# A change to a kernel

A Trainium2 kernel in raw Bass. Each change is traced through the code before it is run; then its result is given, and at the end why.

## The inputs

From the reference program:

~~~python
kernel_name = 'mk_gnn_preln_d2_gnn_r8_4a5d30'
~~~

The reference program's inputs, by name, type and shape:

~~~text
x: float32 [6250, 256]
src: int32 [106250]
dst: int32 [106250]
edge_attr_4: float32 [106250, 4]
edge_attr_8: float32 [106250, 8]
node_vec1: float32 [6250, 1]
L0_gnn_W_sc0: float32 [64, 64]
L0_gnn_W_sc1: float32 [64, 64]
L0_gnn_W_lin1_0: float32 [64, 64]
L0_gnn_W_lin1_1: float32 [64, 64]
L0_gnn_fc_w0: float32 [8, 64]
L0_gnn_fc_w1: float32 [64, 256]
L0_gnn_W_lin2_0: float32 [128, 64]
L0_gnn_W_lin2_1: float32 [128, 64]
L1_gnn_W0: float32 [256, 256]
L1_gnn_al0: float32 [4, 64]
L1_gnn_ar0: float32 [4, 64]
L1_gnn_b0: float32 [256]
L1_gnn_W1: float32 [256, 256]
L1_gnn_al1: float32 [4, 64]
L1_gnn_ar1: float32 [4, 64]
L1_gnn_b1: float32 [256]
~~~

## The kernel

This version passes the check below. Parts that the changes do not touch are left out, as marked.

~~~python
from contextlib import ExitStack
import concourse.bass as bass
from concourse import mybir
F32 = mybir.dt.float32
I32 = mybir.dt.int32
ACT = mybir.ActivationFunctionType
ALU = mybir.AluOpType
AX = mybir.AxisListType
P = 128
N = 6250
E = 106250
D = 256
MUL = 64
HEADS = 4
HF = D // HEADS
NBAS = 8
RN = 64
G = 8
GE = G * P
NG = -(-E // GE)
NTILES = NG * G
EP = NG * GE
NW = 128
PB = 2 * P
NPB = 2 * -(-(N + NW) // (2 * PB))
NC = NPB * PB
NT = NC // P
SPARE = NC - NW
QV = 2
VP = -(-(NG + NC // NW + 12) // QV)
VT = QV * VP
MIN_QUADS, MAX_QUADS = -(-NG // 4), -(-(NG + N // NW) // 4)
FLAG_COLS = (NG + 1) * GE // P
SCRATCH = 10240 + 256
ZW = D + 2 * HEADS
LOW = -1.0e38
EPS = 1e-5
INV_M = MUL ** -0.5
C_S = 0.3826834261417389
C_X = 0.9238795042037964
OUT_SCALE = C_X * (2 * MUL) ** -0.5 / 4.0 * RN ** -0.5
INV_SQRT3 = 3.0 ** -0.5
NEG_SLOPE = 0.2
class Mem:
    pass
def allocate(nc, ctx, io):
    m = Mem()
    m.io = io
    m.sems = ctx
    def sb(name, shape, dt=F32):
        return ctx.enter_context(nc.sbuf_tensor(name, shape, dt))
    def dram(name, shape, dt=F32):
        return nc.dram_tensor(name, shape, dt, kind="Internal").ap()
    m.h_rows = dram("h_rows", (NC, D))
    m.x_skip = dram("x_skip", (NC, D))
    m.x1_rows = dram("x1_rows", (NC, D))
    m.hT = [dram(f"hT{l}", (NPB, P, 2 * PB)) for l in range(2)]
    m.z_rows = [dram(f"z_rows{l}", (NC, ZW)) for l in range(2)]
    m.den_rows = dram("den_rows", (HEADS, NC))
    m.er_parts = [dram(f"er_parts{l}", (NC, 12), mybir.dt.bfloat16) for l in range(2)]
    m.same_seg = dram("same_seg", ((NG + 1) * GE,))
    m.steps_i = dram("steps_i", (2, VT), I32)
    m.steps_f = dram("steps_f", (1, VT))
    m.nodes = sb("nodes", [P, 5 * NC])
    m.scratch = sb("scratch", [P, SCRATCH])
    m.src = sb("src_sb", [P, NTILES], I32)
    m.dst = sb("dst_sb", [P, NTILES], I32)
    m.sh = sb("sh_sb", [P, NTILES * 4])
    m.base_col = sb("base_col", [P, VT])
    m.tab = sb("tab", [1, 2 * VT + 1], I32)
    m.nsteps = sb("nsteps", [1, 2], I32)
    m.nvec = sb("nvec", [P, 3 * NT])
    m.ident = sb("ident", [P, P])
    m.cols = sb("cols", [P, NW])
    m.fc0 = sb("fc0_sb", [2 * NBAS, P])
    m.fc1 = sb("fc1_sb", [P, 4 * MUL])
    m.lin1 = sb("lin1_sb", [P, 2, 4 * MUL])
    m.lin2 = sb("lin2_sb", [P, 4, P])
    m.wz = [sb(f"wz{l}", [P, 2, ZW]) for l in range(2)]
    m.bias = [sb(f"bias{l}", [P, 2]) for l in range(2)]
    m.headsel = sb("headsel", [HEADS, 2, P])
    m.eps = sb("eps", [P, 1])
    m.carry = sb("carry", [HEADS, 2])
    return m
def table_group(m, v):
    return m.tab[0:1, bass.ds(v, 1)]
def table_base(m, v):
    return m.tab[0:1, bass.ds(v + (VT + 1), 1)]
def load_group(eng, m, v):
    return eng.value_load(table_group(m, v), min_val=0, max_val=NG - 1)
def load_base(eng, m, v):
    return eng.value_load(table_base(m, v), min_val=0, max_val=SPARE)
def load_steps(eng, m):
    return eng.value_load(m.nsteps[0:1, 0:1], min_val=MIN_QUADS, max_val=MAX_QUADS)
def setup_stage(nc, m):
    io = m.io
    with ExitStack() as ctx:
        def sb(name, shape, dt=F32):
            return ctx.enter_context(nc.sbuf_tensor(name, shape, dt))
        def sem(name):
            return m.sems.enter_context(nc.semaphore(name))
        free = [0]
        def part(parts, width, dt=F32):
            a = m.scratch[0:parts, free[0]:free[0] + width]
            free[0] += width
            return a if dt == F32 else a.bitcast(dt)
        ends = part(1, 2 * NG, I32)
        span = part(1, NG, I32)
        span7 = part(1, NG, I32)
        wins = part(1, NG)
        ones_row = part(1, NG)
        incl = part(1, NG)
        rows2 = part(1, 2 * NG)
        total = part(1, 1, I32)
        ones_lhs = part(1, VP)
        vcol = part(VP, QV)
        gcols = part(VP, NG)
# ... lines 118 to 140 left out
        def _(sp):
            sp.dma_start(ends, io["dst_ends"]).then_inc(s_ends, 16)
            sp.dma_start(dst_a, io["dst_line"][0:(NG + 1) * GE].rearrange("(p j) -> p j", p=P)).then_inc(s_dstrows, 16)
            sp.dma_start(dst_b, io["dst_line"][1:(NG + 1) * GE + 1].rearrange("(p j) -> p j", p=P)).then_inc(s_dstrows, 16)
            sp.dma_start(m.src[:, :], io["src_t"]).then_inc(s_edges, 16)
            sp.dma_start(m.dst[:, :], io["dst_t"]).then_inc(s_edges, 16)
            sp.dma_start(m.sh[:, :], io["sh_t"]).then_inc(s_edges, 16)
            sp.wait_ge(s_zero, 1)
            todo = [(m.nvec[:, 0:NT], io["nvec_t"]),
                    (m.fc0[0:NBAS, 0:RN], io["fc_w0"]), (m.fc0[NBAS:2 * NBAS, RN:2 * RN], io["fc_w0"]),
                    (m.fc1[0:RN, :], io["fc_w1"]), (m.fc1[RN:2 * RN, :], io["fc_w1"])]
            for c in range(2):
                for half in range(2):
                    rows = slice(half * MUL, half * MUL + MUL)
                    at = half * MUL
                    scalar_part = c == 0 and half == 0
                    todo.append((m.lin1[rows, c, at:at + MUL], io["W_lin1_0" if scalar_part else "W_lin1_1"]))
                    todo.append((m.lin1[rows, c, 2 * MUL + at:2 * MUL + at + MUL],
                                 io["W_sc0" if scalar_part else "W_sc1"]))
            lo, hi = slice(0, MUL), slice(MUL, 2 * MUL)
# ... lines 161 to 169 left out
            for dst, src in todo:
                sp.dma_start(dst, src).then_inc(s_w, 16)
# ... lines 172 to 175 left out
            for q in range(QV):
                at = slice(q * VP, (q + 1) * VP)
# ... lines 178 to 185 left out
            sp.dma_start(m.base_col[:, :], m.steps_f[0, :].partition_broadcast(P)).then_inc(s_tabback, 16)
# ... lines 187 to 190 left out
        def _(pool):
# ... lines 192 to 199 left out
            nc.gpsimd.iota(m.cols[:], [[1, NW]], base=0, channel_multiplier=0, allow_small_or_imprecise_dtypes=True)
# ... lines 201 to 209 left out
        def _(dve):
# ... lines 211 to 225 left out
            done(V.tensor_tensor(span, ends[:, NG:2 * NG], ends[:, 0:NG], ALU.subtract))
            done(V.tensor_scalar(span7, span, NW.bit_length() - 1, None, ALU.arith_shift_right))
            done(V.tensor_scalar(wins, span7, 1.0, None, ALU.add))
            done(V.tensor_tensor_scan(incl, ones_row, wins, 0.0, ALU.mult, ALU.add))
            done(V.tensor_tensor(rows2[:, 0:NG], incl, wins, ALU.subtract))
            done(V.scalar_tensor_tensor(rows2[:, NG:2 * NG], rows2[:, 0:NG], -float(NW), ends[:, 0:NG],
                                        ALU.mult, ALU.add))
            marks["rows"] = count[0]
# ... lines 234 to 238 left out
            for q in range(QV):
# ... lines 240 to 244 left out
                done(V.scalar_tensor_tensor(h, gcols, c[:, 1:2], ps_rows[:, NG:2 * NG], ALU.is_equal, ALU.mult))
                done(V.tensor_reduce(c[:, 2:3], h, AX.X, ALU.add))
                done(V.scalar_tensor_tensor(c[:, 3:4], vcol[:, q:q + 1], float(NW), c[:, 2:3], ALU.mult, ALU.add))
# ... lines 248 to 255 left out
            assert (marks["rows"], marks["table"], marks["flags"]) == (ROWS_DONE, TABLE_DONE, FLAGS_DONE), marks
# ... lines 257 to 260 left out
            V.tensor_scalar(m.lin2[0:MUL, 2, 0:MUL], m.lin2[0:MUL, 2, 0:MUL], INV_SQRT3, None, ALU.mult)
            for l in range(2):
                for k in range(2):
                    a = att[:, (2 * l + k) * D:(2 * l + k + 1) * D].rearrange("p (o d) -> p o d", o=1)
                    w = att_w.rearrange("p (c d) -> p c d", c=2)
                    done(V.tensor_tensor(w, m.wz[l][:, :, 0:D], a.broadcast_to([P, 2, D]), ALU.mult))
# ... lines 267 to 293 left out
def rows_of(t, n):
    return t[bass.ds(n * PB, PB), :].rearrange("(t p) d -> p t d", p=P)
# ... lines 296 to 299 left out
def node_buffers(m, tag):
# ... lines 301 to 311 left out
    b.rows = part(2 * ZW)
# ... lines 313 to 326 left out
        ins = V.bn_stats(b.stat[u][:, 6 * t:6 * t + 6], x[:, t, :])
# ... lines 328 to 330 left out
        ins = V.bn_aggr(b.mv[u][:, 2 * t:2 * t + 2], b.stat[u][:, 6 * t:6 * t + 6])
# ... lines 332 to 342 left out
def input_stage(nc, m):
    V = nc.vector
    with ExitStack() as ctx:
        def sem(name):
            return m.sems.enter_context(nc.semaphore("in_" + name))
        def ps(name, cols):
            return ctx.enter_context(nc.psum_tensor("in_" + name, [P, cols], F32))
# ... lines 350 to 353 left out
        s_go, s_bn, s_mv, s_sd, s_rs, s_nm, s_h, s_pT, s_hT, s_pO, s_rows, s_skip = [
            sem(n) for n in ("go", "bn", "mv", "sd", "rs", "nm", "h", "pT", "hT", "pO", "rows", "skip")]
# ... lines 356 to 360 left out
        def _(sp):
# ... lines 362 to 367 left out
            def store(n, r):
                u = r % 2
                sp.wait_ge(s_rows, n + 1)
                sp.dma_start(rows_of(m.h_rows, n), tile(b.rows[u])).then_inc(st_rows[u], 16)
# ... lines 372 to 384 left out
        def _(dve):
# ... lines 386 to 390 left out
            def skip(n, r):
# ... lines 392 to 395 left out
                for t in range(2):
                    zc = m.nvec[:, bass.ds(n * 2 + (2 * NT + t), 1)]
                    V.scalar_tensor_tensor(sk[:, t, 0:MUL], pO[u][t][:, D:D + MUL], zc, sk[:, t, 0:MUL],
                                           ALU.mult, ALU.add)
                    ins = V.scalar_tensor_tensor(
                        sk[:, t, MUL:D].rearrange("p (v c) -> p v c", c=3),
                        pO[u][t][:, D + MUL:2 * D].rearrange("p (c v) -> p v c", c=3), zc,
                        sk[:, t, MUL:D].rearrange("p (v c) -> p v c", c=3), ALU.mult, ALU.add)
# ... lines 404 to 406 left out
        def _(act):
            def sd(n, r):
                deviation(nc, act, m, b, r % 2, n, s_mv, s_sd)
            def hidden(n, r):
# ... lines 411 to 413 left out
                for t in range(2):
                    nc.scalar.activation(h[:, t, 0:MUL], x[:, t, 0:MUL], ACT.Relu,
                                         bias=b.nm[u][:, t:t + 1], scale=b.rs[u][:, t:t + 1])
                    ins = nc.scalar.activation(h[:, t, MUL:D].rearrange("p (c v) -> p v c", c=3),
                                               x[:, t, MUL:D].rearrange("p (v c) -> p v c", c=3), ACT.Relu,
                                               bias=b.nm[u][:, t:t + 1], scale=b.rs[u][:, t:t + 1])
                ins.then_inc(s_h, 1)
            def copy_hT(n, r):
                act.wait_ge(s_pT, n + 1)
                wait_slot(act, s_pO, n, 2)
                nc.scalar.copy(b.hT[r % 2], pT[r % 2][:]).then_inc(s_hT, 1)
            def rows(n, r):
# ... lines 426 to 428 left out
                for t in range(2):
                    zs = m.nvec[:, bass.ds(n * 2 + (NT + t), 1)]
                    ins = nc.scalar.activation(tile(b.rows[u])[:, t, :], pO[u][t][:, 0:D], ACT.Copy, scale=zs)
                ins.then_inc(s_rows, 1)
            in_order(act, (0, hidden), (-1, sd), (1, copy_hT), (2, rows))
# ... lines 434 to 437 left out
                h = tile(b.h[u])
                pe.wait_ge(s_h, n + 1)
                for c in range(2):
                    for t in range(2):
                        ins = nc.tensor.transpose(pT[u][:, c * PB + t * P:c * PB + (t + 1) * P],
                                                  h[:, t, c * P:(c + 1) * P], m.ident[:])
                ins.then_inc(s_pT, 1)
            def products(n, r):
                u = r % 2
                pe.wait_ge(s_hT, n + 1)
                wait_slot(pe, s_rows, n, 2)
                for t in range(2):
                    for c in range(2):
                        out = pO[u][t][:, :].rearrange("p (k f) -> p k f", k=2)[:, :, c * P:(c + 1) * P]
                        ins = nc.tensor.matmul(out, b.hT[u][:, c * PB + t * P:c * PB + (t + 1) * P],
                                               m.lin1[:, c, :], start=(c == 0), stop=True, skip_group_check=True)
                ins.then_inc(s_pO, 1)
            in_order(pe, (0, transposes), (1, products))
def conv_edge_stage(nc, m):
    V = nc.vector
    with ExitStack() as ctx:
        def sem(name):
            return m.sems.enter_context(nc.semaphore("ce_" + name))
        free, free_nodes = [0], [4 * NC]
        def part(width, parts=P, slots=2):
            a = [m.scratch[0:parts, free[0] + u * width:free[0] + (u + 1) * width] for u in range(slots)]
            free[0] += slots * width
            assert free[0] <= SCRATCH
            return a
        def nodes_part(width, slots):
            a = [m.nodes[:, free_nodes[0] + u * width:free_nodes[0] + (u + 1) * width] for u in range(slots)]
            free_nodes[0] += slots * width
            assert free_nodes[0] <= 5 * NC
            return a
        xg = part(G * D)
        hot = part(4 * NW)
        hidT = part(GE // 2)
        ea8 = part(GE // 2, 2 * NBAS, 1)[0]
        msg = nodes_part(2 * 12 * MUL, 4)
        sh = part(4 * G)
        idx = ctx.enter_context(nc.sbuf_tensor("ce_idx", [P, 2, G], I32))
        rel = ctx.enter_context(nc.sbuf_tensor("ce_rel", [P, 2, G], F32))
        ps_w = [ctx.enter_context(nc.psum_tensor(f"ce_w{j}", [P, 2, 4, MUL], F32)) for j in range(4)]
        ps_hid = ctx.enter_context(nc.psum_tensor("ce_hid", [P, GE // 2], F32))
        ps_sum = [ctx.enter_context(nc.psum_tensor(f"ce_sum{u}", [P, 4, NW], F32)) for u in range(2)]
        ea8_in = sem("ea8_in")
        got = [sem(f"gathered{u}") for u in range(2)]
        sp_done, sh_ready, idx_ready, pool_go, hid_ps, hid_ready, w_ready, rel_ready = [
            sem(n) for n in ("sp_done", "sh_ready", "idx_ready", "pool_go", "hid_ps", "hid_ready", "w_ready", "rel_ready")]
        hot_ready = sem("hot_ready")
        d_raw = sem("d_raw")
        d_scaled = sem("d_scaled")
        d_two = sem("d_two")
        d_ready = sem("d_ready")
        msg_ready = sem("msg_ready")
        scaled = sem("scaled")
        pair_summed = sem("pair_summed")
        added = sem("added")
        block = ctx.enter_context(nc.Block())
        def blocks_of(a):
            return a.rearrange("p (t b f) -> p t b f", t=2, b=12)
        def harmonic(g, k, c):
            return m.sh[:, bass.ds(g * (4 * G) + (4 * k + c), 1)]
        @block.sync
        def _(sp):
            def load(v):
                g = load_group(sp, m, v)
                sp.dma_start(ea8, m.io["ea8_t"][bass.ds(g * 2 * NBAS, 2 * NBAS), :]).then_inc(ea8_in, 16)
            quads = load_steps(sp, m)
            load(0)
            with sp.Fori(0, quads * 2) as half:
                for u in range(2):
                    sp.wait_ge(hid_ps, half * 2 + (u + 1))
                    load(half * 2 + (u + 1))
            sp.wait_ge(ea8_in, quads * 64 + 16).then_inc(sp_done, 1)
        @block.scalar
        def _(act):
            quads = load_steps(act, m)
            def stage_idx(v, u):
                g = load_group(act, m, v)
                nc.scalar.copy(idx[:, u, :], m.src[:, bass.ds(g * G, G)]).then_inc(idx_ready, 1)
            def stage_sh(v, u):
                g = load_group(act, m, v)
                nc.scalar.copy(sh[u], m.sh[:, bass.ds(g * (4 * G), 4 * G)]).then_inc(sh_ready, 1)
            def silu(v, u):
                act.wait_ge(hid_ps, v + 1)
                nc.scalar.activation(hidT[u], ps_hid[:, :], ACT.Silu, scale=NBAS ** -0.5).then_inc(hid_ready, 1)
            def scale(v, j, g):
# ... lines 526 to 535 stand in the diff
            stage_sh(0, 0)
            silu(0, 0)
            with act.Fori(0, quads * 2) as half:
                for u in range(2):
                    v = half * 2 + u
                    g = load_group(act, m, v)
                    for j in range(4):
                        scale(v, j, g)
                        if j == 0:
                            silu(v + 1, 1 - u)
                        if j == 1:
                            stage_sh(v + 1, 1 - u)
                    stage_idx(v + 2, u)
        @block.gpsimd
        def _(pool):
            quads = load_steps(pool, m)
            with pool.Fori(0, quads * 2) as half:
                for u in range(2):
                    pool.wait_ge(idx_ready, half * 2 + (u + 1)).then_inc(pool_go, 1)
                    for k in range(G):
                        nc.gpsimd.indirect_dma_start(
                            xg[u][:, k * D:(k + 1) * D], None, m.h_rows,
                            bass.IndirectOffsetOnAxis(ap=idx[:, u, k:k + 1], axis=0)).then_inc(got[u], 16)
        @block.tensor
        def _(pe):
            quads = load_steps(pe, m)
            def hidden(v):
                pe.wait_ge(ea8_in, v * 16 + 16)
                nc.tensor.matmul(ps_hid[:, :], m.fc0[:, :], ea8, start=True, stop=True).then_inc(hid_ps, 1)
            def weights(v, u, j):
# ... lines 566 to 575 stand in the diff
                pe.wait_ge(d_ready, v * 4 + (j + 1))
                if j % 2 == 0:
                    pe.wait_ge(hot_ready, v * 2 + (j // 2 + 1))
                if j == 0:
                    pe.wait_ge(added, v + 1)
                for t in range(2):
                    at = 2 * (j % 2) + t
                    for c in range(4):
                        blocks = blocks_of(msg[j])[:, t, 2 * c:2 * c + 2, :].rearrange("p b f -> p (b f)")
                        ins = nc.tensor.matmul(ps_sum[u][:, c, :], blocks, hot[j // 2][:, at * NW:(at + 1) * NW],
                                               start=(j == 0 and t == 0 and c == 0), stop=(j == 3 and t == 1),
                                               skip_group_check=True)
                ins.then_inc(pair_summed, 1)
            pe.sem_inc(pair_summed, 4)
            hidden(0)
            weights(0, 0, 0)
            weights(0, 0, 1)
            with pe.Fori(0, quads * 2) as half:
                for u in range(2):
                    v = half * 2 + u
                    for j in range(4):
                        if j < 2:
                            weights(v, u, j + 2)
                        else:
                            weights(v + 1, 1 - u, j - 2)
                        if j == 0:
                            hidden(v + 1)
                        sums(v, u, j)
        @block.vector
# ... lines 605 to 611 stand in the diff
                w = ps_w[j]
                n = v * 4 + j
                dve.wait_ge(pair_summed, n + 1)
                dve.wait_ge(w_ready, n + 1)
                if j == 0:
                    dve.wait_ge(got[u], (v - u) * 64 + 16 * G)
                    dve.wait_ge(sh_ready, v + 1)
                V.tensor_tensor(d, w[:, :, 3:4, :].broadcast_to([P, 2, 3, MUL]), h1, ALU.mult).then_inc(d_raw, 1)
# ... lines 620 to 626 stand in the diff
                dve.wait_ge(d_scaled, v * 4 + (j + 1))
                V.tensor_tensor(out[:, :, 9, :], out[:, :, 9, :], out[:, :, 10, :], ALU.add).then_inc(d_two, 1)
                if between is not None:
                    between()
                dve.wait_ge(d_two, v * 4 + (j + 1))
                V.tensor_tensor(out[:, :, 4, :], out[:, :, 9, :], out[:, :, 11, :], ALU.add).then_inc(d_ready, 1)
            def relative(v, u):
                g = load_group(dve, m, v)
                V.tensor_scalar(rel[:, u, :], m.dst[:, bass.ds(g * G, G)], m.base_col[:, bass.ds(v, 1)], None,
                                ALU.subtract).then_inc(rel_ready, 1)
# ... lines 637 to 646 stand in the diff
                dve.wait_ge(added, v + 2)
                cols = m.nodes[:, 0:4 * NC].rearrange("p (c n) -> p c n", c=4)[:, :, bass.ds(base, NW)]
                V.tensor_tensor(cols, cols, ps_sum[u][:, :, :], ALU.add).then_inc(added, 1)
            V.memset(ps_sum[1][:], 0.0).then_inc(added, 1)
            relative(0, 0)
            one_hots(0, 0, 0)
            with dve.Fori(0, quads * 2) as half:
                for u in range(2):
                    v = half * 2 + u
                    for j in range(4):
                        products(v, u, j)
                        if j == 1:
                            add_window(v - 1, 1 - u)
                            sum_d(v, j, lambda: one_hots(v, u, 1))
                        elif j == 2:
                            sum_d(v, j, lambda: relative(v + 1, 1 - u))
                        else:
                            sum_d(v, j)
                        if j == 3:
                            dve.wait_ge(pair_summed, v * 4 + (2 + 4))
                            one_hots(v + 1, 1 - u, 0)
            add_window(quads * 4 - 1, 1)
def conv_node_stage(nc, m):
    V = nc.vector
    with ExitStack() as ctx:
        def sem(name):
            return m.sems.enter_context(nc.semaphore("cn_" + name))
        def ps(name, cols):
            return ctx.enter_context(nc.psum_tensor("cn_" + name, [P, cols], F32))
        b = node_buffers(m, "l0out")
        pX = [ps(f"pX{u}", 512) for u in range(2)]
        pT = [ps(f"pT{u}", 512) for u in range(2)]
        pZ = [[ps(f"pZ{u}{t}", ZW) for t in range(2)] for u in range(2)]
        x_in = [sem(f"x_in{r}") for r in range(4)]
        y_in, s_parts, s_zero, pool_go, s_pX, s_x1, s_go, s_bn, s_mv, s_sd, s_rs, s_nm, s_h, s_pT, s_hT, s_pZ, s_rows = [
            sem(n) for n in ("y", "parts", "zeroed", "pool_go", "pX", "x1", "go", "bn", "mv", "sd", "rs", "nm", "h", "pT", "hT",
                             "pZ", "rows")]
        st_x1, st_hT, st_rows, st_parts = [[sem(f"st_{n}{u}") for u in range(2)] for n in ("x1", "hT", "rows", "parts")]
        cols = chunks(m.nodes[:, 0:4 * NC], 4)
        block = ctx.enter_context(nc.Block())
        @block.sync
        def _(sp):
            def load(n, r):
                wait_slot(sp, s_x1, n)
                sp.dma_start(tile(b.x[r]), rows_of(m.x_skip, n)).then_inc(x_in[r], 16)
            def store_x1(n, r):
                u = r % 2
                sp.wait_ge(s_x1, n + 1)
                sp.dma_start(rows_of(m.x1_rows, n), tile(b.skip[u])).then_inc(st_x1[u], 16)
            def store_hT(n, r):
                u = r % 2
                sp.wait_ge(s_hT, n + 1)
                sp.dma_start(m.hT[0][bass.ds(n, 1), :, :].rearrange("o p n -> (o p) n"), b.hT[u]).then_inc(st_hT[u], 16)
            def store_rows(n, r):
                store_table(sp, m, b, 0, n, r % 2, s_rows, s_parts, st_rows, st_parts)
            for st in (st_x1, st_hT, st_rows, st_parts):
                for u in range(2):
                    sp.sem_inc(st[u], 16)
            in_order(sp, (-2, load), (0, store_x1), (2, store_hT), (3, store_rows))
            for st in (st_x1, st_hT, st_rows, st_parts):
                for u in range(2):
                    sp.wait_ge(st[u], NPB * 8 + 16)
        @block.gpsimd
        def _(pool):
            def zero_columns(n, r):
                pool.wait_ge(y_in, n + 1).then_inc(pool_go, 1)
                nc.gpsimd.tensor_copy(cols[:, 0:3, bass.ds(n * PB, PB)], zeros_of(b))
            def parts(n, r):
                er_in_parts(nc, pool, b, n, r % 2, s_rows, s_parts, st_parts, pool_go)
            nc.gpsimd.memset(b.zero, 0.0).then_inc(s_zero, 1)
            pool.wait_ge(s_zero, 1)
            in_order(pool, (-1, zero_columns), (3, parts))
        @block.tensor
        def _(pe):
            def outputs(n, r):
                u = r % 2
                y = chunks(b.y[u], 4)
                pe.wait_ge(y_in, n + 1)
                for t in range(2):
                    out = pX[u][:, t * D:(t + 1) * D].rearrange("p (b f) -> p b f", b=4)
# ... lines 727 to 744 left out
        def _(dve):
            def fixed(n, r):
                wait_slot(dve, s_pX, n, 2)
                V.tensor_copy(chunks(b.y[r % 2], 4), cols[:, :, bass.ds(n * PB, PB)]).then_inc(y_in, 1)
            def state(n, r):
# ... lines 750 to 755 left out
                for t in range(2):
                    zc = m.nvec[:, bass.ds(n * 2 + t, 1)]
                    V.scalar_tensor_tensor(x1[:, t, 0:MUL], pX[u][:, t * D:t * D + MUL], zc, x[:, t, 0:MUL],
                                           ALU.mult, ALU.add)
                    ins = V.scalar_tensor_tensor(
                        x1[:, t, MUL:D].rearrange("p (v c) -> p v c", c=3),
                        pX[u][:, t * D + MUL:(t + 1) * D].rearrange("p (c v) -> p v c", c=3), zc,
                        x[:, t, MUL:D].rearrange("p (v c) -> p v c", c=3), ALU.mult, ALU.add)
# ... lines 764 to 770 left out
        def _(act):
            def sd(n, r):
                deviation(nc, act, m, b, r % 2, n, s_mv, s_sd)
            def hidden(n, r):
                u = r % 2
                act.wait_ge(s_nm, n + 1)
                for t in range(2):
                    ins = nc.scalar.activation(tile(b.h[u])[:, t, :], tile(b.skip[u])[:, t, :], ACT.Relu,
                                               bias=b.nm[u][:, t:t + 1], scale=b.rs[u][:, t:t + 1])
                ins.then_inc(s_h, 1)
            def copy_hT(n, r):
# ... lines 782 to 785 left out
                nc.scalar.copy(b.hT[u], pT[u][:]).then_inc(s_hT, 1)
            def rows(n, r):
                table_rows(nc, act, b, n, r % 2, pZ, s_pZ, s_parts, st_rows, s_rows)
            in_order(act, (1, hidden), (0, sd), (2, copy_hT), (3, rows))
# ... lines 790 to 797 left out
def table_rows(nc, act, b, n, u, pZ, s_pZ, s_parts, st_rows, s_rows):
# ... lines 799 to 802 left out
    for t in range(2):
        ins = nc.scalar.copy(b.rows[u][:, t * ZW:(t + 1) * ZW], pZ[u][t][:, :])
    ins.then_inc(s_rows, 1)
def store_table(sp, m, b, layer, n, u, s_rows, s_parts, st_rows, st_parts):
    sp.wait_ge(s_rows, n + 1)
    sp.dma_start(rows_of(m.z_rows[layer], n), tile(b.rows[u], ZW)).then_inc(st_rows[u], 16)
    sp.wait_ge(s_parts, n * 5 + 5)
    sp.dma_start(rows_of(m.er_parts[layer], n), tile(b.parts[u], 12)).then_inc(st_parts[u], 16)
def zeros_of(b):
    return b.zero.rearrange("p (o n) -> p o n", o=1).broadcast_to([P, 3, PB])
def er_in_parts(nc, pool, b, n, u, s_rows, s_parts, st_parts, go):
    er = b.rows[u].rearrange("p (t w) -> p t w", t=2)[:, :, D + HEADS:ZW]
# ... lines 815 to 820 left out
    for a in (1, 2):
        pool.wait_ge(s_parts, done + (2 * a - 1)).then_inc(go, 1)
        nc.gpsimd.tensor_tensor(rest, er if a == 1 else rest, parts[:, :, a - 1, :], ALU.subtract).then_inc(s_parts, 1)
        pool.wait_ge(s_parts, done + 2 * a).then_inc(go, 1)
        nc.gpsimd.tensor_copy(parts[:, :, a, :], rest).then_inc(s_parts, 1)
def gat_edge_stage(nc, m, layer):
    V = nc.vector
# ... lines 828 to 831 left out
    with ExitStack() as ctx:
        def sem(name):
            return m.sems.enter_context(nc.semaphore(f"ge{layer}_" + name))
        def sb(name, shape, dt=F32):
            return ctx.enter_context(nc.sbuf_tensor(f"ge{layer}_" + name, shape, dt))
        def ps(name, shape):
            return ctx.enter_context(nc.psum_tensor(f"ge{layer}_" + name, shape, F32))
# ... lines 839 to 850 left out
        sel = [part(G * NW) if r < 3 else scratch(G * NW) for r in range(4)]
        selT = part(GE // 2).bitcast(BF)
        zs = [scratch(G * D) for u in range(2)]
        seg = [scratch(GE + 2, HEADS) for u in range(2)]
        top = scratch(GE, HEADS)
        idx = part(4 * G).bitcast(I32).rearrange("p (r k) -> p r k", r=4)
        rel = part(2 * G).rearrange("p (u k) -> p u k", u=2)
# ... lines 858 to 865 left out
        ps_eT = ps("eT", [HEADS, GE])
        ps_selT = ps("selT", [P, GE])
# ... lines 868 to 870 left out
        FAC = 3 * NW
        er_in = [sem(f"er_in{u}") for u in range(2)]
        seg_in = [sem(f"seg_in{u}") for u in range(2)]
        got = [sem(f"gathered{r}") for r in range(4)]
        (sp_done, pe_go, er_summed, idx_ready, pool_go, rel_ready, sel_ready, selT_ps, selT_ready, er_ready, raw_ready,
         score_ready, eT_ready, fwd_ready, max_ready, carry_ready, maxT_ready, diff_ready, ex_ready, zs_ready,
         zs_act_ready, scaled, summed, added) = [
            sem(n) for n in ("sp_done", "pe_go", "er_summed", "idx_ready", "pool_go", "rel_ready", "sel_ready", "selT_ps",
# ... lines 879 to 884 left out
        def _(sp):
            quads = load_steps(sp, m)
            def load_er(v, u):
                base = load_base(sp, m, v)
                sp.dma_start(erw[:, u, :], m.er_parts[layer][bass.ds(base, NW), :]).then_inc(er_in[u], 16)
            def load_seg(v, u):
                g = load_group(sp, m, v)
                sp.dma_start(seg[u][:, 0:GE + 1],
                             m.same_seg[bass.ds(g * GE, GE + 1)].partition_broadcast(HEADS)).then_inc(seg_in[u], 16)
# ... lines 894 to 907 left out
        def _(act):
            quads = load_steps(act, m)
            def stage_idx(v, r):
                g = load_group(act, m, v)
                nc.scalar.copy(idx[:, r, :], m.src[:, bass.ds(g * G, G)]).then_inc(idx_ready, 1)
            def copy_selT(v):
                act.wait_ge(selT_ps, v + 1)
                for k in range(2):
                    at = slice(k * GE // 2, (k + 1) * GE // 2)
                    nc.scalar.copy(selT[:, at], ps_selT[:, at]).then_inc(selT_ready, 1)
# ... lines 918 to 921 left out
            with act.Fori(0, quads) as quad:
                for r in range(4):
# ... lines 924 to 929 left out
                    for k in range(G - ACT_TILES, G):
                        for h in range(HEADS):
                            ins = nc.scalar.activation(zs[u][:, k * D + h * HF:k * D + (h + 1) * HF],
                                                       zg[r][:, k * ZW + h * HF:k * ZW + (h + 1) * HF], ACT.Copy,
                                                       scale=ex[u][:, k * HEADS + h:k * HEADS + h + 1])
# ... lines 935 to 940 left out
        def _(pool):
            quads = load_steps(pool, m)
            def gather(r):
                for k in range(G):
                    nc.gpsimd.indirect_dma_start(
                        zg[r][:, k * ZW:(k + 1) * ZW], None, m.z_rows[layer],
                        bass.IndirectOffsetOnAxis(ap=idx[:, r, k:k + 1], axis=0)).then_inc(got[r], 16)
# ... lines 948 to 954 left out
        def _(pe):
# ... lines 956 to 979 left out
            with pe.Fori(0, quads) as quad:
                for r in range(4):
# ... lines 982 to 996 left out
                    for k in range(G):
# ... lines 998 to 1003 left out
                        s = sel[r][:, k * NW:(k + 1) * NW]
                        for c in range(2):
                            nc.tensor.matmul(ps_sum[u][:, c * NW:(c + 1) * NW],
                                             zs[u][:, k * D + c * P:k * D + (c + 1) * P], s,
                                             start=False, stop=(k == G - 1), skip_group_check=True)
                        ins = nc.tensor.matmul(ps_sum[u][0:HEADS, 2 * NW:3 * NW], per_head(ex[u][:, :])[:, k, :], s,
# ... lines 1010 to 1012 left out
        def _(dve):
            quads = load_steps(dve, m)
            cols = m.nodes[:, 0:2 * NC].rearrange("p (c n) -> p c n", c=2)
            den = m.nodes[0:HEADS, 2 * NC:3 * NC]
            def relative(v, u):
                g = load_group(dve, m, v)
                V.tensor_scalar(rel[:, u, :], m.dst[:, bass.ds(g * G, G)], m.base_col[:, bass.ds(v, 1)], None,
                                ALU.subtract).then_inc(rel_ready, 1)
            def one_hots(v, r):
                dve.wait_ge(rel_ready, v + 1)
                V.tensor_tensor(sel[r].rearrange("p (k n) -> p k n", k=G),
                                m.cols[:, :].rearrange("p (o n) -> p o n", o=1).broadcast_to([P, G, NW]),
                                rel[:, r % 2, :].rearrange("p (k o) -> p k o", o=1).broadcast_to([P, G, NW]),
                                ALU.is_equal).then_inc(sel_ready, 1)
            def scores(v, r, gathered):
# ... lines 1028 to 1031 left out
                dve.wait_ge(got[r], gathered)
                rows = zg[r].rearrange("p (k w) -> p k w", k=G)
                V.tensor_tensor(per_head(raw[:, :]), rows[:, :, D:D + HEADS], per_head(part_sum[:, :]), ALU.add
# ... lines 1035 to 1038 left out
            def scale_first(v, u, base):
                dve.wait_ge(summed, v + 2)
                dve.wait_ge(added, v + 2)
                first = cols[:, :, bass.ds(base, 1)]
                V.tensor_tensor(first, first, ps_sum[u][:, FAC:FAC + 2].rearrange("p (c o) -> p c o", o=1), ALU.mult)
                V.tensor_scalar(den[:, bass.ds(base, 1)], den[:, bass.ds(base, 1)], fac[u][:, :], None,
                                ALU.mult).then_inc(scaled, 1)
            def add_window(v, u, base):
                dve.wait_ge(scaled, v + 2)
                window = cols[:, :, bass.ds(base, NW)]
                V.tensor_tensor(window, window, ps_sum[u][:, 0:2 * NW].rearrange("p (c n) -> p c n", c=2), ALU.add)
                dwin = den[:, bass.ds(base, NW)]
                V.tensor_tensor(dwin, dwin, ps_sum[u][0:HEADS, 2 * NW:3 * NW], ALU.add).then_inc(added, 1)
# ... lines 1052 to 1059 left out
            with dve.Fori(0, quads) as quad:
                for r in range(4):
# ... lines 1062 to 1066 left out
                    V.tensor_tensor_scan(top, seg[u][:, 0:GE], ps_eT[:, :], m.carry[:, u:u + 1], ALU.add, ALU.max
# ... lines 1068 to 1070 left out
                    V.tensor_tensor_scan(top[:, ::-1], seg[u][:, GE:0:-1], top[:, ::-1], LOW, ALU.add, ALU.max
                                         ).then_inc(max_ready, 1)
                    dve.wait_ge(max_ready, v + 1)
                    V.scalar_tensor_tensor(fd[u][:, :], m.carry[:, u:u + 1], seg[u][:, 0:1], top[:, 0:1],
                                           ALU.add, ALU.subtract)
                    V.tensor_copy(m.carry[:, 1 - u:2 - u], top[:, GE - 1:GE]).then_inc(carry_ready, 1)
# ... lines 1077 to 1079 left out
                    V.tensor_tensor(diff[u][:, :], score[u][:, :], ps_max[:, :], ALU.subtract).then_inc(diff_ready, 1)
# ... lines 1081 to 1085 left out
                    weight = ex[u][:, :].rearrange("p (k h o) -> p k h o", k=G, o=1).broadcast_to([P, G, HEADS, HF])
                    for k in (slice(0, SPLIT), slice(SPLIT, G - ACT_TILES)):
# ... lines 1088 to 1093 left out
def gat_node_stage(nc, m, layer):
    V = nc.vector
    with ExitStack() as ctx:
        def sem(name):
            return m.sems.enter_context(nc.semaphore(f"gn{layer}_" + name))
        def ps(name, cols):
            return ctx.enter_context(nc.psum_tensor(f"gn{layer}_" + name, [P, cols], F32))
# ... lines 1101 to 1105 left out
        den_moved, s_max, s_den, s_pR, s_t, s_v, s_neg, s_ex, s_em, s_hT, s_pT, s_pZ, s_rows, s_parts, s_zero, pool_go = [
            sem(n) for n in ("den_moved", "max", "den", "pR", "t", "v", "neg", "ex", "em", "hT", "pT", "pZ", "rows", "parts", "zeroed", "pool_go")]
        st_hT, st_rows, st_parts = [[sem(f"st_{n}{u}") for u in range(2)] for n in ("hT", "rows", "parts")]
# ... lines 1109 to 1111 left out
        def _(sp):
            def load_den(n, r):
                wait_slot(sp, s_pR, n)
                sp.dma_start(b.den[r], m.den_rows[:, bass.ds(n * PB, PB)]).then_inc(den_in[r], 16)
            def load_x(n, r):
                wait_slot(sp, s_hT, n)
                sp.dma_start(b.x[r], m.hT[layer][bass.ds(n, 1), :, :].rearrange("o p n -> (o p) n")).then_inc(x_in[r], 16)
# ... lines 1119 to 1122 left out
            def store_hT(n, r):
                u = r % 2
                if layer == 0:
                    sp.wait_ge(s_hT, n + 1)
                    sp.dma_start(m.hT[1][bass.ds(n, 1), :, :].rearrange("o p n -> (o p) n"), b.hT[u]).then_inc(st_hT[u], 16)
            def store_rows(n, r):
# ... lines 1129 to 1131 left out
                else:
                    sp.wait_ge(s_rows, n + 1)
                    sp.dma_start(rows_of(m.io["out"], n), tile(b.rows[u])).then_inc(st_rows[u], 16)
# ... lines 1135 to 1178 left out
        def _(dve):
            cols = chunks(m.nodes[:, 0:2 * NC])
# ... lines 1181 to 1187 left out
            def state(n, r):
# ... lines 1189 to 1193 left out
                V.tensor_tensor(t, cols[:, :, bass.ds(n * PB, PB)], chunks(pR[u][:, :]), ALU.mult).then_inc(s_t, 1)
# ... lines 1195 to 1199 left out
                if layer == 0:
                    V.tensor_copy(every[:, :, bass.ds(n * PB, PB)], zeros_of(b))
# ... lines 1202 to 1210 left out
            def output(n, r):
# ... lines 1212 to 1215 left out
                V.tensor_tensor(b.rows[u][:, 0:2 * D], pT[u][:, :], b.skip[r], ALU.add).then_inc(s_rows, 1)
# ... lines 1217 to 1221 left out
        def _(act):
            def exponential(n, r):
                h = b.h[r % 2]
                act.wait_ge(s_v, n + 1)
                nc.scalar.activation(h, b.x[r], ACT.Relu, scale=-1.0).then_inc(s_neg, 1)
                act.wait_ge(s_neg, n + 1)
                nc.scalar.activation(h, h, ACT.Exp, scale=-1.0).then_inc(s_ex, 1)
                act.wait_ge(s_ex, n + 1)
                nc.scalar.activation(h, h, ACT.Copy, bias=-1.0).then_inc(s_em, 1)
            def rows(n, r):
                table_rows(nc, act, b, n, r % 2, pZ, s_pZ, s_parts, st_rows, s_rows)
            if layer == 0:
                in_order(act, (0, exponential), (2, rows))
# ... lines 1235 to 1248 left out
def kernel(**inputs):
# ... lines 1250 to 1253 left out
    def padded(rows, n, fill=0):
        out = np.full((n,) + rows.shape[1:], fill, rows.dtype)
        out[:rows.shape[0]] = rows
        return out
    dst = padded(a["dst"], EP, N)
    line = np.full((NG + 1) * GE + 1, N, dst.dtype)
    line[0] = -1
    line[1:1 + EP] = dst
    arrays = {
# ... lines 1263 to 1265 left out
        "dst_t": np.ascontiguousarray(dst.reshape(NTILES, P).T),
        "dst_line": line,
        "dst_ends": np.concatenate([dst[0::GE], dst[GE - 1::GE]]).reshape(1, 2 * NG),
        "sh_t": np.ascontiguousarray(padded(a["edge_attr_4"], EP).reshape(NTILES, P, 4).transpose(1, 0, 2)).reshape(P, 4 * NTILES),
        "ea8_t": np.ascontiguousarray(padded(a["edge_attr_8"], EP).reshape(NG, 2, GE // 2, NBAS).transpose(0, 1, 3, 2)).reshape(NG * 2 * NBAS, GE // 2),
# ... lines 1271 to 1284 left out
~~~

## The check

Each version is built for the chip and then run in the instruction-level simulator with its race detector on. The run must end, and the outputs must be finite and agree with the reference within bounds. A version can fail by a data race, a semaphore race, a deadlock, NaN or inf, wrong values, a read of memory that it has not written, or a refusal by the build. The simulator fills memory that was never written with NaN and refuses most reads of bytes that still belong to an earlier tile.

## Change 1, to the kernel above

~~~diff
--- before.py
+++ after.py
@@ -526,10 +526,10 @@
                 act.wait_ge(msg_ready, v * 4 + (j + 1))
                 for t in range(2):
                     out = blocks_of(msg[j])[:, t, :, :].rearrange("p b f -> p (b f)")
-                    nc.scalar.activation(out[:, 0:4 * MUL], out[:, 0:4 * MUL], ACT.Copy, scale=harmonic(g, 2 * j + t, 0))
+                    nc.scalar.activation(out[:, 0:4 * MUL], out[:, 0:4 * MUL], ACT.Copy, scale=harmonic(g, j + 4 * t, 0))
                     for c in range(3):
                         ins = nc.scalar.activation(out[:, (5 + c) * MUL:(6 + c) * MUL], out[:, 8 * MUL:9 * MUL], ACT.Copy,
-                                                   scale=harmonic(g, 2 * j + t, 1 + c))
+                                                   scale=harmonic(g, j + 4 * t, 1 + c))
                 ins.then_inc(scaled, 1)
             for u in range(2):
                 stage_idx(u, u)
@@ -566,10 +566,9 @@
                 if j == 0:
                     pe.wait_ge(hid_ready, v + 1)
                 for t in range(2):
-                    half, col = divmod((2 * j + t) * P, GE // 2)
-                    rows = slice(half * RN, half * RN + RN)
+                    rows = slice(t * RN, t * RN + RN)
                     ins = nc.tensor.matmul(ps_w[j][:, t, :, :].rearrange("p k f -> p (k f)"),
-                                           hidT[u][rows, col:col + P], m.fc1[rows, :], start=True, stop=True)
+                                           hidT[u][rows, j * P:(j + 1) * P], m.fc1[rows, :], start=True, stop=True)
                 ins.then_inc(w_ready, 1)
             def sums(v, u, j):
                 pe.wait_ge(scaled, v * 4 + (j + 1))
@@ -605,7 +604,7 @@
         def _(dve):
             quads = load_steps(dve, m)
             def products(v, u, j):
-                tiles = xg[u].rearrange("p (k b f) -> p k b f", k=G, b=4)[:, 2 * j:2 * j + 2, :, :]
+                tiles = xg[u].rearrange("p (k b f) -> p k b f", k=G, b=4)[:, j:G:4, :, :]
                 out = blocks_of(msg[j])
                 d = out[:, :, 9:12, :]
                 h1 = tiles[:, :, 1:4, :]
@@ -620,7 +619,7 @@
                 V.tensor_tensor(out[:, :, 0:9:8, :], w[:, :, 0:2, :], tiles[:, :, 0:1, :].broadcast_to([P, 2, 2, MUL]), ALU.mult)
                 V.tensor_tensor(out[:, :, 1:4, :], w[:, :, 2:3, :].broadcast_to([P, 2, 3, MUL]), h1, ALU.mult).then_inc(msg_ready, 1)
                 dve.wait_ge(d_raw, n + 1)
-                s = sh[u].rearrange("p (k c o) -> p k c o", c=4, o=1)[:, 2 * j:2 * j + 2, 1:4, :]
+                s = sh[u].rearrange("p (k c o) -> p k c o", c=4, o=1)[:, j:G:4, 1:4, :]
                 V.tensor_tensor(d, d, s.broadcast_to([P, 2, 3, MUL]), ALU.mult).then_inc(d_scaled, 1)
             def sum_d(v, j, between=None):
                 out = blocks_of(msg[j])
@@ -637,10 +636,10 @@
             def one_hots(v, u, half):
                 if half == 0:
                     dve.wait_ge(rel_ready, v + 1)
-                V.tensor_tensor(hot[half].rearrange("p (k n) -> p k n", k=4),
-                                m.cols[:, :].rearrange("p (o n) -> p o n", o=1).broadcast_to([P, 4, NW]),
-                                rel[:, u, 4 * half:4 * half + 4].rearrange("p (k o) -> p k o", o=1).broadcast_to([P, 4, NW]),
-                                ALU.is_equal).then_inc(hot_ready, 1)
+                of = rel[:, u, :].rearrange("p (t k o) -> p k t o", t=2, o=1)[:, 2 * half:2 * half + 2]
+                V.tensor_tensor(hot[half].rearrange("p (k t n) -> p k t n", k=2, t=2),
+                                m.cols[:, :].rearrange("p (a o n) -> p a o n", a=1, o=1).broadcast_to([P, 2, 2, NW]),
+                                of.broadcast_to([P, 2, 2, NW]), ALU.is_equal).then_inc(hot_ready, 1)
             def add_window(v, u):
                 base = load_base(dve, m, v)
                 dve.wait_ge(pair_summed, v * 4 + (4 + 4))
~~~

### Trace

1. The hunks, in order.
- ScalarE `scale`: the harmonic index goes from `2 * j + t` to `j + 4 * t`; reads `m.sh`, writes `msg[j]`.
- TensorE `weights`: `rows` is now `t * RN` onward and the columns `j * P:(j + 1) * P`; reads `hidT[u]` and `m.fc1`, writes `ps_w[j][:, t]`, increments `w_ready`.
- VectorE `products`: `tiles` is `xg[u]` at `j:G:4`.
- VectorE `products`: `s` is `sh[u]` at `j:G:4`.
- VectorE `one_hots`: `rel[:, u, :]` is read as `p k t o`; `hot[half]` is written as `k t n`; increments `hot_ready`.

2. The new pairing. With G = 8, `msg[j]` slot t now holds edge tile k = j + 4t: j = 0 gives tiles 0 and 4, j = 1 gives 1 and 5, j = 3 gives 3 and 7. Every tile appears once. Does each reader agree?

3. `harmonic(g, k, c)` reads column `g * 32 + 4 * k + c`. For j = 3, t = 1, c = 3 this is g·32 + 31, inside the group. `sh_t` is laid out tile-major with 4 columns per tile, so the index is tile j + 4t. `s` at `j:G:4` takes the same tiles, step 16 elements, shape [P, 2, 3, 1]. `stage_sh` copies all 32 columns before `dve.wait_ge(sh_ready, v + 1)` at j = 0 is met.

4. `tiles` at `j:G:4` steps 4·256 = 1024 elements, far below the 16-bit step limit, within the 2048-wide `xg[u]`. Is tile 4 landed at j = 0? The wait is `dve.wait_ge(got[u], (v - u) * 64 + 16 * G)`: v = 0 gives 128, v = 1 gives 128 on `got[1]`, v = 2 gives 256. That is all eight gathers of the trip, so tile 4 is covered.

5. `hidT` layout. `ea8_t` is `reshape(NG, 2, GE // 2, NBAS).transpose(0, 1, 3, 2)`: rows 0-7 hold edges 0-511, rows 8-15 edges 512-1023. `fc0` is block-diagonal, so `hidT` partitions 0-63 hold tiles 0-3 and partitions 64-127 tiles 4-7. New: t picks the half, column j·128 picks the tile, giving k = 4t + j. The values match. `m.fc1` holds `fc_w1` in both halves, and both operands start at partition 64t.

6. `one_hots`. `rel[:, u, :]` as `(t k o)` with t = 2, k = 4 puts tile 4t + k at (k, t). Half 0 takes k = 0, 1, half 1 takes k = 2, 3. `hot[half]` slot `2 * k_local + t` holds tile 4t + 2·half + k_local. `sums` reads `hot[j // 2]` at `at = 2 * (j % 2) + t`. For j = 1, t = 1: `hot[0]` slot 3, tile 4 + 0 + 1 = 5. For j = 2, t = 0: `hot[1]` slot 0, tile 2. For j = 3, t = 1: `hot[1]` slot 3, tile 7. All equal j + 4t. The operands have three free dims: out steps (256, 128, 1), `of` steps (1, 4, 0), `m.cols` steps (0, 0, 1). All start at partition 0. `relative` writes all 8 columns in one instruction, and half 0 waits `rel_ready >= v + 1`; half 1 of the same trip comes later on VectorE's FIFO queue. The write region of `hot` and the count on `hot_ready` are unchanged.

7. No instruction, wait or increment is added or removed. Each of `w_ready`, `scaled`, `d_scaled` and `msg_ready` still rises 4 per trip and `hot_ready` 2.

8. PSUM placement in `weights`. `ps_w[j]` is [P, 2, 4, 64] fp32: 512 values, 2048 bytes per partition, the size of one bank. The stage holds 4 such tensors, `ps_hid` at 2048 bytes and two `ps_sum` at 2048 bytes: 14336 of 16384 bytes, seven banks. So `ps_w[j][:, 0]` is bytes 0-1023 and `ps_w[j][:, 1]` bytes 1024-2047 of the same bank. Both outputs span 128 partitions, since the stationary operand `hidT[u][rows, ...]` has 128 columns: all four quadrants.

9. Row tiles before the change. `divmod((2 * j + t) * P, 512)`: j = 0 gives (0, 0), (0, 128); j = 1 gives (0, 256), (0, 384); j = 2 gives (1, 0), (1, 128); j = 3 gives (1, 256), (1, 384). Both matmuls into one `ps_w[j]` used the same rows. Rows changed only between j = 1 and j = 2, and between j = 3 and the next j = 0, where the bank changed too.

10. Row tiles after the change. In `weights(0, 0, 0)`, t = 0 has K = 64 at partitions 0-63 and t = 1 has K = 64 at partitions 64-127. The Trainium skill, TensorE: Matmul & The Clock Gate, states that the row position comes from the operands' start partition and that matmuls in distinct row groups run concurrently, a few ns apart; matmuls start and end in program order, which does not forbid overlap. So the pair is two row tiles of one tiling mode, writing 256 fp32 columns each into one bank, same quadrants.

11. Does anything separate them? The loop is `for t in range(2)` with the matmuls back to back; `ins.then_inc(w_ready, 1)` sits on the second only, and `pe.wait_ge(hid_ready, v + 1)` precedes the first. No semaphore lies between t = 0 and t = 1. The Trainium skill, PSUM — Partial Sum Buffer, states that different row tiles may not access one bank at the same time, that software must synchronise them, and that two such writes into one bank × quadrant raise the collision error at 4 or more fp32 columns per matmul. Disjoint columns do not help. This is a PSUM bank conflict, first at `weights(0, 0, 0)` before the loop, and again on every call up to `weights(quads * 4, 0, 1)` in the last trip.

12. Written-bits in that bank. Both matmuls have `start=True, stop=True`; the second clears bits, not data, and nothing accumulates there, so that part is harmless.

13. Neighbours. In the loop `weights` is followed by `hidden` (bank `ps_hid`) or `sums` (bank `ps_sum[u]`), and in the prologue by `weights(0, 0, 1)` into `ps_w[1]`: different banks each time. Reuse of `hidT[u]`: `silu(v + 1, 1 - u)` follows `scale(v, 0)`, which waits `msg_ready >= 4v + 1`, hence `w_ready >= 4v + 1`, by which all four weights of trip v − 1 are complete, whichever rows they read.

14. Weighing. The index permutation is consistent across ScalarE, TensorE and VectorE, and the waits cover the wider reads. The one fault is the unordered pair of row-tile writes into `ps_w[j]`, present on every schedule from the first `weights` call. The build may refuse such a pair first, but no printed line shows such a check. The forecast is a PSUM bank conflict, reported as a data race.

Verdict before the run: it fails with a data race (chance of passing: 14 in 100).

### Result

The version failed with a data race.

~~~text
PsumBankConflict: PSUM bank conflict (core 0): PE WRITE(ce_w0) and the earlier PE WRITE(ce_w0) both use PSUM bank 0, partitions 0-31, and nothing orders them: the earlier instruction is PE instruction #211 and engine PE is only synchronized with PE instructions through #210. PSUM collision: two Tensor Engine matmuls from different row tiles (stationary operands at SBUF partitions 0 and 64, tiling mode 64x128) write the same PSUM bank quadrant (partitions 0-127 and 0-127) without ordering. The PE array runs different row tiles of one tiling mode concurrently; on trn2 this is NRT error 1004 (PSUM_COLLISION) at 4 or more fp32 columns per matmul and silently wrong sums at 1-2 columns.
Prior Instruction I-2076 :  PE Matmult wait:S[ce_hid_ready]>=1 out=[dt.float32@ce_w0_set:[[512, 128], [1, 256]]] in=[dt.float32@fc1_sb_set:[[256, 64], [1, 256]], dt.float32@scratch_set+5120:[[10496, 64], [1, 128]]] start_tensor_calc=True stop_tensor_calc=True tile_size=(64, 128) tile_position=(0, 0) 
Current Instruction I-2077 :  PE Matmult out=[dt.float32@ce_w0_set+256:[[512, 128], [1, 256]]] in=[dt.float32@fc1_sb_set+16384:[[256, 64], [1, 256]], dt.float32@scratch_set+676864:[[10496, 64], [1, 128]]] start_tensor_calc=True stop_tensor_calc=True tile_size=(64, 128) tile_position=(64, 0)  update:S[ce_w_ready]++1
~~~

## Trying a fix

Step 11 found this fault: the message's I-2076 and I-2077 are `weights(0, 0, 0)` at t = 0 (row position 0) and t = 1 (row position 64, offset +256 in `ce_w0`). PE is synchronized only through #210; a wait must cover #211.

~~~diff
--- before.py
+++ after.py
@@ -568,7 +568,8 @@
                 for t in range(2):
                     rows = slice(t * RN, t * RN + RN)
-                    ins = nc.tensor.matmul(ps_w[j][:, t, :, :].rearrange("p k f -> p (k f)"),
-                                           hidT[u][rows, j * P:(j + 1) * P], m.fc1[rows, :], start=True, stop=True)
-                ins.then_inc(w_ready, 1)
+                    if t == 1:
+                        pe.wait_ge(w_ready, v * 8 + (2 * j + 1))
+                    nc.tensor.matmul(ps_w[j][:, t, :, :].rearrange("p k f -> p (k f)"),
+                                     hidT[u][rows, j * P:(j + 1) * P], m.fc1[rows, :], start=True, stop=True).then_inc(w_ready, 1)
             def sums(v, u, j):
                 pe.wait_ge(scaled, v * 4 + (j + 1))
@@ -612,5 +613,5 @@
                 n = v * 4 + j
                 dve.wait_ge(pair_summed, n + 1)
-                dve.wait_ge(w_ready, n + 1)
+                dve.wait_ge(w_ready, v * 8 + (2 * j + 2))
                 if j == 0:
                     dve.wait_ge(got[u], (v - u) * 64 + 16 * G)
~~~

The t = 1 matmul now waits for t = 0 of the same call, and `products` waits for both, at 8 increments per trip. Reuse of `ps_w[j]` by the next trip is ordered through `d_ready` in `sums`. The new risk is a count slip or a semaphore race on `w_ready`; later increments follow the counted ones in TensorE order, as before. No semaphore or PSUM space is added, so a pass is likely. Chance of passing: 90 in 100.

The patched version passed the check.

The patched version passed: with the wait between t = 0 and t = 1, the simulator finds no conflict and the outputs agree; it was not run on a chip. The patch cures the fault. It keeps the new pairing but gives up the overlap of the two row tiles inside one `weights` call. Another cure would place each row tile in its own bank, with the reads of `ps_w[j]` in `products` changed to match. Seven of the eight banks are already in use, so the four `j` could not each have two banks: banks would have to be shared between them, with waits for the earlier reuse.

## Why change 1 failed

The rule that decides the case is in the Trainium skill, PSUM — Partial Sum Buffer: different row tiles may not write one bank × quadrant at once, and software must order them. Before the change, `divmod((2 * j + t) * P, GE // 2)` gave both matmuls of a call the same `half`, so each bank saw one row tile.

A chip would be harmed too: at 256 columns per matmul, the message and that page give error 1004 (not run).

The trace in hindsight. Steps 8 to 11 decided it, and they hold. Step 8 inferred bank alignment from sizes; the message's "bank 0" settles it for `ce_w0`. Step 14's doubt is settled: the build did not refuse the pair. The value agreement of steps 3 to 6 was open after the first run, which stopped at the conflict; the patched version keeps those index changes, and its outputs passed the check. Step 7's count for `w_ready` holds for change 1; in the patched version it rises 8 per trip.

To carry over. When a change re-pairs matmuls of K = 64 or less so that operand start partitions differ between neighbours, list for each PSUM bank which row tiles write it. Two different row tiles of one tiling mode that write one bank × quadrant need separate banks or quadrants, or a semaphore wait or an explicit drain between them, even with disjoint columns.
